# A change to a kernel

A Trainium2 kernel in raw Bass. Each change is traced through the code before it is run; then its result is given, and at the end why.

## The inputs

From the reference program:

~~~python
kernel_name = 'mk_recurrent_d2_jaxref_r8_4e01af'
~~~

The reference program's inputs, by name, type and shape:

~~~text
L0_attn_x: float32 [4, 1024, 128]
L0_attn_W_in: float32 [512, 128]
L0_attn_conv_w: float32 [256, 1, 4]
L0_attn_conv_b: float32 [256]
L0_attn_W_x: float32 [32, 256]
L0_attn_W_dt: float32 [256, 256]
L0_attn_b_dt: float32 [256]
L0_attn_A_log: float32 [16]
L0_attn_D_param: float32 [256]
L0_attn_W_out: float32 [128, 256]
L0_attn_ln_g: float32 [256]
L0_attn_ln_b: float32 [256]
L0_ffn_wg: float32 [128, 8]
L0_ffn_W: float32 [8, 128, 128]
L0_ffn_b: float32 [8, 128]
L1_attn_Wq: float32 [128, 128]
L1_attn_bq: float32 [128]
L1_attn_Wk: float32 [128, 128]
L1_attn_bk: float32 [128]
L1_attn_Wv: float32 [128, 128]
L1_attn_bv: float32 [128]
L1_attn_Wo: float32 [128, 128]
L1_attn_bo: float32 [128]
L1_ffn_gate_w: float32 [128, 8]
L1_ffn_w1: float32 [8, 128, 512]
L1_ffn_w2: float32 [8, 512, 128]
~~~

## The kernel

This version passes the check below. Parts that the changes do not touch are left out, as marked.

~~~python
from contextlib import ExitStack
import numpy as np
import concourse.bass as bass
from concourse import mybir
F32 = mybir.dt.float32
BF16 = mybir.dt.bfloat16
I32 = mybir.dt.int32
ALU = mybir.AluOpType
ACT = mybir.ActivationFunctionType
AX_X = mybir.AxisListType.X
P = 128
B, T, D = 4, 1024, 128
NBLK = T // P
HALF = T // 2
DI, NH2 = 256, 2
NS = 16
TAPS = 4
E = 8
CAP0 = B * T // E
K1 = 2 * T // E
H, HD = 16, 8
HG = 4
HID = 512
EPS = 1e-5
PARTS = 96
ONE_BITS = 29
def mixed_layers(nc, t, out):
    with ExitStack() as ctx:
        def sb(name, shape, dt=F32, stack=ctx):
            return stack.enter_context(nc.sbuf_tensor(name, shape, dt))
        def sem(name):
            return ctx.enter_context(nc.semaphore(name))
        ps = ctx.enter_context(nc.psum_tensor("ps", [P, 8, HALF], F32))
        def banks(b, n, parts=P):
            return ps[0:parts, b:b + n, :].rearrange("p b c -> p (b c)")
        def over(ap, axis, n):
            v = ap.unsqueeze(axis)
            shape = list(v.shape)
            shape[axis] = n
            return v.broadcast_to(shape)
# ... lines 41 to 63 left out
        def sb0(name, shape, dt=F32):
            return sb(name, shape, dt, l0)
# ... lines 66 to 89 left out
        hs = [sb0(f"hs{i}", [P, NH2, T]) for i in range(2)]
        hc = [sb0(f"hc{i}", [P, NH2, T]) for i in range(2)]
        c_sb = [sb0(f"c_sb{i}", [P, T]) for i in range(2)]
# ... lines 93 to 95 left out
        first = sb0("first", [P, NBLK])
# ... lines 97 to 114 left out
        q_op = sb("q_op", [PARTS, H, T], BF16)
        k_op = sb("k_op", [PARTS, H, T], BF16)
        big = [sb(f"big{i}", [P, HG, T]) for i in range(2)]
        v_tok = sb("v_tok", [P, NBLK, P])
        v_grp = sb("v_grp", [P, NBLK, HG, 32])
        top = sb("top", [P, H * NBLK])
        top_parts = sb("top_parts", [P, 3, P], BF16)
        top_rest = sb("top_rest", [P, P])
        o_T = sb("o_T", [P, T])
# ... lines 124 to 141 left out
        flat = [t_[:].rearrange("p h t -> p (h t)") for t_ in big]
# ... lines 143 to 145 left out
        acc = attT
        hid = [flat[0][:, j * T:(j + 1) * T] for j in range(4)]
        gate_sb = [flat[1][:, j * T:(j + 1) * T] for j in range(2)]
        grest = flat[1][0:PARTS, 2 * T:3 * T]
        gmid = flat[1][0:PARTS, 3 * T:3 * T + T // 2].bitcast(BF16)
        weighted = flat[1][:, 3 * T + HALF:4 * T]
        parts_dram = nc.dram_tensor("parts_dram", (2, 3, P, T), BF16, kind="Internal").ap()
        top_dram = nc.dram_tensor("top_dram", (3, H * NBLK, P), BF16, kind="Internal").ap()
        sems = {}
        def S(name):
            if name not in sems:
                sems[name] = sem(name)
            return sems[name]
# ... lines 159 to 166 left out
        N_LOADS = 16 * len(loads)
# ... lines 168 to 173 left out
        HID_AHEAD = 8
        EXP_AHEAD = 5
        TILE = (0, 1, 2, 0, 1, 2, 0, 1)
        LAG = (2, 2, 5, 3, 3, 3, 3, 3)
        conv_b, b_dt, ln_g, ln_b, d_par = (chan[:, i, :] for i in range(5))
        def alone(engine):
            engine.sem_inc(S("passed"), 1)
        block = ctx.enter_context(nc.Block())
        @block.sync
        def _(sp):
# ... lines 184 to 190 left out
            def store_parts(b, i):
                sp.wait_ge(S("qk_parts_ready"), 2 * b + i + 1)
                sp.dma_start(parts_dram[i].rearrange("j p t -> p j t"), qk_parts[i]).then_inc(S("parts_stored"), 16)
            with sp.Fori(0, B) as b:
# ... lines 195 to 199 left out
                for i in range(3):
                    for j in range(3):
                        r = (3 * i + j) * HD
                        sp.dma_start(q_op[r:r + HD], parts_dram[0, i].rearrange("(h d) t -> d h t", d=HD)).then_inc(S("ops_loaded"), 16)
                        sp.dma_start(k_op[r:r + HD], parts_dram[1, j].rearrange("(h d) t -> d h t", d=HD)).then_inc(S("ops_loaded"), 16)
                sp.wait_ge(S("top_parts_ready"), b + 1)
                sp.dma_start(top_dram.rearrange("j r q -> r j q"), top_parts[:]).then_inc(S("top_stored"), 16)
                sp.wait_ge(S("top_stored"), 16 * b + 16)
                sp.dma_start(q_op[72:75], top_dram.rearrange("j (h k) q -> j h (k q)", h=H)).then_inc(S("top_loaded"), 16)
                with sp.Fori(0, E // 2) as e2:
                    for i in range(2):
# ... lines 211 to 218 left out
        def _(pool):
# ... lines 220 to 222 left out
            i.then_inc(S("taps_ready"), 1)
            pool.sem_inc(S("hc_ready"), 2)
            def times_c(i, n):
                pool.wait_ge(S("scanned"), n + 3)
                pool.wait_ge(S("c_ready"), n + 2)
                pool.wait_ge(S("summed"), n + 1)
                nc.gpsimd.tensor_tensor(hc[i][:], hs[i][:], over(c_sb[i][:], 1, NH2),
                                        ALU.mult).then_inc(S("hc_ready"), 1)
            with pool.Fori(0, B) as b:
                pool.wait_ge(S("u1_ready"), b + 1)
                nc.gpsimd.tensor_tensor(hc[0][:], hs[1][:], dA[0][:], ALU.subtract).then_inc(S("lost_ready"), 1)
                with pool.Fori(0, NS // 2) as s2:
                    for i in range(2):
                        times_c(i, b * NS + s2 * 2 + i)
        @block.scalar
        def _(act):
            A = nc.scalar.activation
            act.wait_ge(S("w_loaded"), N_LOADS)
            A(a_exp[:], a_log[:], ACT.Exp).then_inc(S("a_exp_ready"), 1)
            act.sem_inc(S("c_ready"), 1)
            act.wait_ge(S("setup"), 1)
            def decay(i, s, n):
                act.wait_ge(S("scanned"), n + 1)
                act.wait_ge(S("dt_seen"), 1)
                A(dA[i][:, :, 1:], dt_[:, :, 1:], ACT.Exp, scale=a_neg[:, bass.ds(s, 1)]).then_inc(S("decay_ready"), 1)
            def keep_c(i, n):
                act.wait_ge(S("c_ps"), n + 1)
                act.wait_ge(S("hc_ready"), n + 1)
                A(c_sb[i][:], banks(2, 2), ACT.Copy).then_inc(S("c_ready"), 1)
            with act.Fori(0, B) as b:
                act.wait_ge(S("var_ready"), 2 * b + 1)
                A(std[:], mv[:, :, 1], ACT.Sqrt, bias=eps_col[:]).then_inc(S("std_ready"), 1)
                act.wait_ge(S("xnT_ps"), 2 * b + 1)
                A(xnT[:, TAPS - 1:], banks(0, 2), ACT.Copy).then_inc(S("xnT_ready"), 1)
                act.wait_ge(S("z_ps"), b + 1)
                A(zs[:].rearrange("p h t -> p (h t)"), banks(2, 4), ACT.Silu).then_inc(S("zs_ready"), 1)
# ... lines 259 to 291 left out
                act.wait_ge(S("yc_ready"), b + 1)
                A(dA[0][:], hs[1][:], ACT.Square).then_inc(S("sq_ready"), 1)
                act.wait_ge(S("yvar_ps"), b + 1)
                A(c_sb[0][:], banks(2, 2), ACT.Ln, bias=eps_col[:]).then_inc(S("lnvar"), 1)
                act.wait_ge(S("lnvar"), b + 1)
                A(c_sb[1][:], c_sb[0][:], ACT.Exp, scale=-0.5).then_inc(S("yrstd_ready"), 1)
                act.wait_ge(S("yn_ready"), b + 1)
                for h in range(NH2):
# ... lines 300 to 303 left out
                act.wait_ge(S("xnT_ps"), 2 * b + 2)
                A(xnT[:, TAPS - 1:], banks(0, 2), ACT.Copy).then_inc(S("xnT_ready"), 1)
                act.wait_ge(S("lg_ready"), 2 * b + 2)
                A(ex[:], lg[:], ACT.Exp).then_inc(S("ex_ready"), 1)
            act.sem_inc(S("hid_ready"), 2)
            act.sem_inc(S("gate_sb_ready"), 1)
            act.wait_ge(S("w1_loaded"), N_LOADS1)
            with act.Fori(0, B) as b:
                for i in range(2):
                    act.wait_ge(S("rot_ready"), 2 * b + i + 1)
                    A(qk_parts[i][:, 0, :], rot[i][0], ACT.Copy).then_inc(S("qk_part1"), 1)
                for i in range(2):
                    act.wait_ge(S("qk_rest"), 2 * b + i + 1)
                    A(qk_parts[i][:, 1, :], rot[i][1], ACT.Copy).then_inc(S("qk_part2"), 1)
                act.wait_ge(S("top_ps"), b + 1)
                A(top_parts[:, 0, :], ps[:, 0, 0:P], ACT.Copy).then_inc(S("top_part1"), 1)
                act.wait_ge(S("top_rest_ready"), b + 1)
                A(top_parts[:, 1, :], top_rest[:], ACT.Copy).then_inc(S("top_part2"), 1)
                with act.Fori(0, H // HG) as g:
                    with act.Fori(0, NBLK // 2) as k2:
                        for i in range(2):
                            m = b * 32 + g * 8 + k2 * 2 + i
                            act.wait_ge(S("pv_done"), m + 1)
                            for j in range(HG):
                                pos_ = i * HG + j
                                act.wait_ge(S("sT_ps"), m * HG + j + 1)
                                A(big[i][:, j, :], banks(2 * TILE[pos_], 2), ACT.Exp, scale=HD ** -0.5).then_inc(S("exp_done"), 1)
                    act.wait_ge(S("pv_done"), b * 32 + g * 8 + 8 + 2)
                    A(o_T[:], banks(6, 2), ACT.Copy).then_inc(S("o_ready"), 1)
                act.wait_ge(S("attT_ps"), b + 1)
                A(attT[:], banks(0, 2), ACT.Copy).then_inc(S("attT_ready"), 1)
                act.wait_ge(S("s1_ps"), b + 1)
                A(s1T[:], banks(2, 2), ACT.Identity, bias=b_qk[:, 4:5]).then_inc(S("s1_ready"), 1)
                act.wait_ge(S("gpadT_ps"), b + 1)
                A(gparts1[:], banks(0, 2, PARTS), ACT.Copy).then_inc(S("gpart1"), 1)
                act.wait_ge(S("grest_ready"), b + 1)
                A(gparts1[32:64, :], grest[32:64, :], ACT.Copy)
                A(gmid[64:96, :], grest[64:96, :], ACT.Copy).then_inc(S("gpart2"), 1)
                with act.Fori(0, E // 2) as e2:
                    for i in range(2):
                        n = b * E + e2 * 2 + i
                        act.wait_ge(S("gate1_ps"), n + 1)
                        act.wait_ge(S("acc_done"), 2 * n + 2)
                        A(gate_sb[i], banks(0, 2), ACT.Copy).then_inc(S("gate_sb_ready"), 1)
                        for u in range(4):
                            act.wait_ge(S("hid_ps"), 4 * n + u + 1)
                            act.wait_ge(S("hid_used"), 4 * n + u - 3 + HID_AHEAD)
                            A(hid[u], banks(2 + 2 * (u % 2), 2), ACT.Gelu_apprx_tanh).then_inc(S("hid_ready"), 1)
                act.wait_ge(S("acc_done"), 2 * E * b + 2 * E + 4)
                A(acc_bf[:], acc[:], ACT.Copy).then_inc(S("acc_bf_ready"), 1)
                act.wait_ge(S("acc_bf_ready"), b + 1)
                A(silu_bf[:], acc_bf[:], ACT.Silu).then_inc(S("silu_ready"), 1)
        @block.vector
        def _(dve):
            V = nc.vector
# ... lines 359 to 363 left out
            V.memset(gate0[:], 0.0)
            V.memset(taken[:], 0.0)
            dve.wait_ge(S("a_exp_ready"), 1)
            V.tensor_scalar(a_neg[:], a_exp[:], -1.0, None, ALU.mult).then_inc(S("setup"), 1)
            dve.sem_inc(S("scanned"), 2)
            dve.sem_inc(S("b_used"), 1)
            dve.sem_inc(S("parts_ready"), 1)
            dve.sem_inc(S("dt_seen"), 1)
            dve.wait_ge(S("x_loaded"), 16 * B)
            dve.wait_ge(S("w_loaded"), N_LOADS)
            def norm(b, n):
                for k in range(NBLK):
                    i = V.bn_stats(bn[:, k, :], x_all[:, b, k, :])
# ... lines 377 to 389 left out
            def router(b, n, bank, result):
                logits = ps[:, bank, 0:NBLK * E].rearrange("p (k e) -> p k e", e=E)
                dve.wait_ge(S("lg_ps"), n + 1)
                V.tensor_reduce(m8[:], logits, AX_X, ALU.max).then_inc(S("m8_ready"), 1)
                dve.wait_ge(S("m8_ready"), n + 1)
                V.tensor_tensor(lg[:], logits, over(m8[:], 2, E), ALU.subtract).then_inc(S("lg_ready"), 1)
                dve.wait_ge(S("ex_ready"), n + 1)
                V.tensor_reduce(s8[:], ex[:], AX_X, ALU.add).then_inc(S("s8_ready"), 1)
                dve.wait_ge(S("s8_ready"), n + 1)
                V.reciprocal(r8[:], s8[:]).then_inc(S("r8_ready"), 1)
                dve.wait_ge(S("r8_ready"), n + 1)
                V.tensor_tensor(result, ex[:], over(r8[:], 2, E), ALU.mult).then_inc(S("probs_ready"), 1)
                dve.wait_ge(S("probs_ready"), n + 1)
            def remainders(parts, n):
                dve.wait_ge(S("part1"), n + 1)
                dve.wait_ge(S("parts_ready"), n + 1)
                V.tensor_tensor(rest[:], banks(0, 2, PARTS), parts[:], ALU.subtract).then_inc(S("rest_ready"), 1)
                dve.wait_ge(S("rest_ready"), n + 1)
                dve.wait_ge(S("part2"), n + 1)
                V.tensor_tensor(parts[64:96, :], rest[64:96, :], mid[64:96, :], ALU.subtract).then_inc(S("parts_ready"), 1)
            def scan_step(i, n):
                dve.wait_ge(S("b_ps"), n + 1)
                dve.wait_ge(S("hc_ready"), n + 1)
                V.tensor_tensor(hs[i][:], dtx[:], over(banks(0, 2), 1, NH2), ALU.mult).then_inc(S("b_used"), 1)
                dve.wait_ge(S("b_used"), n + 2)
                dve.wait_ge(S("decay_ready"), n + 1)
                h = hs[i][:].rearrange("p h t -> p (h t)")
                V.tensor_tensor_scan(h, dA[i][:].rearrange("p h t -> p (h t)"), h, 0.0,
                                     ALU.mult, ALU.add).then_inc(S("scanned"), 1)
            with dve.Fori(0, B) as b:
                norm(b, 2 * b)
                router(b, 2 * b, 0, probs0[:])
                V.tensor_reduce(pmax[:], probs0[:], AX_X, ALU.max).then_inc(S("pmax_ready"), 1)
                dve.wait_ge(S("pmax_ready"), b + 1)
                V.tensor_tensor(eqw[:], probs0[:], over(pmax[:], 2, E), ALU.is_equal).then_inc(S("eq_ready"), 1)
                dve.wait_ge(S("eq_ready"), b + 1)
                V.tensor_tensor(eqw[:], eqw[:], over(rank_w[:], 1, NBLK), ALU.mult).then_inc(S("eqw_ready"), 1)
                dve.wait_ge(S("eqw_ready"), b + 1)
                V.tensor_reduce(first[:], eqw[:], AX_X, ALU.max).then_inc(S("first_ready"), 1)
                dve.wait_ge(S("first_ready"), b + 1)
                V.tensor_tensor(choice_bf[:], eqw[:], over(first[:], 2, E), ALU.is_equal).then_inc(S("choice_ready"), 1)
                V.tensor_tensor(choice[:], eqw[:], over(first[:], 2, E), ALU.is_equal).then_inc(S("choice_f32_ready"), 1)
                dve.wait_ge(S("pos_ps"), b + 1)
                V.tensor_tensor(pos[:], ps[:, 6, 0:NBLK * E].rearrange("p (k e) -> p k e", e=E),
                                over(taken[:], 1, NBLK), ALU.add).then_inc(S("pos_ready"), 1)
                dve.wait_ge(S("pos_ready"), b + 1)
                dve.wait_ge(S("choice_f32_ready"), b + 1)
                V.scalar_tensor_tensor(kept[:], pos[:], float(CAP0), choice[:], ALU.is_lt, ALU.mult).then_inc(S("kept_ready"), 1)
                V.tensor_tensor(taken[:], taken[:], ps[:, 7, 0:E], ALU.add)
                dve.wait_ge(S("kept_ready"), b + 1)
# ... lines 440 to 447 left out
                dve.wait_ge(S("u_ready"), b + 1)
                V.tensor_scalar(hs[1][:], dA[0][:], 1.0, -1.0, ALU.add, ALU.add).then_inc(S("u1_ready"), 1)
                remainders(gparts, 2 * b + 1)
                dve.wait_ge(S("ln_ready"), b + 1)
                V.tensor_tensor(hs[0][:], hs[0][:], dA[1][:], ALU.add).then_inc(S("relu_ln_ready"), 1)
                dve.wait_ge(S("lost_ready"), b + 1)
                dve.wait_ge(S("relu_ln_ready"), b + 1)
                for i in range(2):
                    V.memset(dA[i][:, :, 0:1], 0.0)
                V.tensor_tensor(dt_[:], hs[0][:], hc[0][:], ALU.subtract).then_inc(S("dt_ready"), 1)
                dve.wait_ge(S("dt_ready"), b + 1)
                V.tensor_tensor(dtx[:], dt_[:], xc[:], ALU.mult).then_inc(S("dtx_ready"), 1)
                for e in range(E):
                    dve.wait_ge(S("gate_ps"), b * E + e + 1)
                    dve.wait_ge(S("ffn_done"), b * E + e + 1)
                    V.tensor_tensor(xg[e % 2][:], xnT[:, TAPS - 1:], banks(2 + 2 * (e % 2), 2), ALU.mult).then_inc(S("xg_ready"), 1)
                with dve.Fori(0, NS // 2) as s2:
                    for i in range(2):
                        scan_step(i, b * NS + s2 * 2 + i)
                dve.wait_ge(S("ymean_ps"), b + 1)
                V.tensor_tensor(hs[1][:], hs[0][:], over(banks(0, 2), 1, NH2), ALU.subtract).then_inc(S("yc_ready"), 1)
                dve.wait_ge(S("yc_ready"), b + 1)
                dve.wait_ge(S("yrstd_ready"), b + 1)
                V.tensor_tensor(hc[0][:], hs[1][:], over(c_sb[1][:], 1, NH2), ALU.mult).then_inc(S("yn_ready"), 1)
                dve.wait_ge(S("yg_ready"), b + 1)
                for h in range(NH2):
                    i = V.scalar_tensor_tensor(hc[0][:, h, :], xc[:, h, :], d_par[:, h:h + 1], hc[1][:, h, :], ALU.mult, ALU.add)
                i.then_inc(S("yd_ready"), 1)
                dve.wait_ge(S("yd_ready"), b + 1)
                V.tensor_tensor(hc[1][:], hc[0][:], zs[:], ALU.mult).then_inc(S("mix_ready"), 1)
                dve.wait_ge(S("s0_ps"), b + 1)
                V.tensor_tensor(c_sb[0][:], s_gT[:], banks(0, 2), ALU.mult).then_inc(S("sg_ready"), 1)
                dve.wait_ge(S("sgT_ps"), b + 1)
                V.tensor_tensor(x_all[:, b].rearrange("p k d -> p (k d)"), x_all[:, b].rearrange("p k d -> p (k d)"),
# ... lines 482 to 490 left out
            V.memset(bit[:], 1 << ONE_BITS)
            V.memset(gpad[:], 0.0)
            V.memset(v_grp[:], 0.0).then_inc(S("setup1"), 1)
            dve.wait_ge(S("setup1"), 1)
            V.memset(v_grp[:, :, :, HD:HD + 1], 1.0).then_inc(S("setup1"), 1)
            dve.sem_inc(S("top_done"), 4)
            dve.sem_inc(S("acc_done"), 4)
            dve.sem_inc(S("thr_step"), 1)
            def by_block(ap):
                return over(ap, 2, NBLK)
            with dve.Fori(0, ONE_BITS + 1) as i:
                dve.wait_ge(S("thr_step"), i + 1)
                V.tensor_tensor(cand[:], thr[:], bit[:], ALU.bitwise_or).then_inc(S("cand_ready"), 1)
# ... lines 504 to 506 left out
                V.scalar_tensor_tensor(step[:], ps[:, 0, 0:B * E].rearrange("p (b e) -> p b e", e=E), float(K1), bit[:],
                                       ALU.is_ge, ALU.mult).then_inc(S("step_ready"), 1)
                dve.wait_ge(S("step_ready"), i + 1)
                V.tensor_scalar(bit[:], bit[:], 1, None, ALU.logical_shift_right)
# ... lines 511 to 515 left out
            V.tensor_scalar(need[:], ps[:, 0, 0:B * E].rearrange("p (b e) -> p b e", e=E), -1.0, float(K1),
                            ALU.mult, ALU.add).then_inc(S("need_ready"), 1)
            dve.wait_ge(S("need_ready"), 1)
            V.tensor_tensor(picked[:], ps[:, 1, 0:B * NBLK * E].rearrange("p (b k e) -> p b k e", b=B, e=E),
                            by_block(need[:]), ALU.is_lt).then_inc(S("need_ready"), 1)
            dve.wait_ge(S("need_ready"), 2)
            V.tensor_tensor(picked[:], picked[:], at_thr[:], ALU.mult).then_inc(S("need_ready"), 1)
            dve.wait_ge(S("need_ready"), 3)
            V.tensor_tensor(picked[:], picked[:], over_thr[:], ALU.add).then_inc(S("need_ready"), 1)
            dve.wait_ge(S("need_ready"), 4)
            V.tensor_tensor(gate1[:], picked[:], probs[:], ALU.mult).then_inc(S("need_ready"), 1)
            dve.wait_ge(S("need_ready"), 5)
            dve.wait_ge(S("w1_loaded"), N_LOADS1)
            with dve.Fori(0, B) as b:
                V.tensor_scalar(xT[:], xn1T_all[:, b, :], 1.0, None, ALU.mult).then_inc(S("xT_ready"), 1)
                for i in range(2):
                    dve.wait_ge(S("qk_ps"), 2 * b + i + 1)
                    V.scalar_tensor_tensor(rot[i][0], banks(4 * i, 2), b_qk[:, 2 * i:2 * i + 1], cos[:], ALU.add, ALU.mult)
                    V.scalar_tensor_tensor(rot[i][1], banks(4 * i + 2, 2), b_qk[:, 2 * i + 1:2 * i + 2], sin[:],
                                           ALU.add, ALU.mult).then_inc(S("halves_ready"), 1)
                    dve.wait_ge(S("halves_ready"), 2 * b + i + 1)
                    V.tensor_tensor(rot[i][0], rot[i][0], rot[i][1], ALU.add).then_inc(S("rot_ready"), 1)
# ... lines 538 to 544 left out
                    V.tensor_tensor(qk_parts[i][:, 2, :], rot[i][1], qk_parts[i][:, 1, :], ALU.subtract).then_inc(S("qk_parts_ready"), 1)
                dve.wait_ge(S("v_ps"), b + 1)
                V.tensor_tensor(v_tok[:], banks(0, 2).rearrange("p (k c) -> p k c", k=NBLK), over(b_v[:], 1, NBLK),
                                ALU.add).then_inc(S("v_ready"), 1)
                with dve.Fori(0, H) as h:
                    for k in range(NBLK):
                        dve.wait_ge(S("s_ps"), b * P + h * NBLK + k + 1)
                        V.tensor_reduce(top[:, bass.ds(h * NBLK + k, 1)], banks(2 * (k % 4), 2), AX_X, ALU.max).then_inc(S("top_done"), 1)
                dve.wait_ge(S("top_part1"), b + 1)
                V.tensor_tensor(top_rest[:], ps[:, 0, 0:P], top_parts[:, 0, :], ALU.subtract).then_inc(S("top_rest_ready"), 1)
                dve.wait_ge(S("top_rest_ready"), b + 1)
                dve.wait_ge(S("top_part2"), b + 1)
                V.tensor_tensor(top_parts[:, 2, :], top_rest[:], top_parts[:, 1, :], ALU.subtract).then_inc(S("top_parts_ready"), 1)
                dve.wait_ge(S("v_ready"), b + 1)
                alone(dve)
                with dve.Fori(0, H // HG) as g:
                    ng = b * 4 + g
                    dve.wait_ge(S("pv_done"), ng * 8 + 2)
                    V.tensor_scalar(v_grp[:, :, :, 0:HD],
                                    v_tok[:, :, bass.ds(g * HG * HD, HG * HD)].rearrange("p k (j d) -> p k j d", j=HG),
                                    1.0, None, ALU.mult).then_inc(S("v_grp_ready"), 1)
                    dve.wait_ge(S("o_ps"), ng + 1)
                    o = banks(0, 2).rearrange("p (k j c) -> p k j c", k=NBLK, j=HG)
                    V.reciprocal(rsum[:], o[:, :, :, HD]).then_inc(S("rsum_ready"), 1)
                    dve.wait_ge(S("rsum_ready"), ng + 1)
                    V.tensor_tensor(att[:, :, bass.ds(g * HG * HD, HG * HD)].rearrange("p k (j d) -> p k j d", j=HG),
                                    o[:, :, :, 0:HD], over(rsum[:], 3, HD), ALU.mult).then_inc(S("att_ready"), 1)
                for i in range(3):
                    j = V.tensor_scalar(gpad[:, :, 32 * i:32 * i + E], gate1[:, b], 1.0, None, ALU.mult)
                j.then_inc(S("gpad_ready"), 1)
                dve.wait_ge(S("gpart1"), b + 1)
                V.tensor_tensor(grest, banks(0, 2, PARTS), gparts1[:], ALU.subtract).then_inc(S("grest_ready"), 1)
                dve.wait_ge(S("grest_ready"), b + 1)
                dve.wait_ge(S("gpart2"), b + 1)
# ... lines 579 to 582 left out
                with dve.Fori(0, E // 2) as e2:
                    for i in range(2):
                        n = b * E + e2 * 2 + i
                        dve.wait_ge(S("gate_sb_ready"), n + 2)
                        for c in range(2):
                            cs = slice(c * HALF, (c + 1) * HALF)
                            dve.wait_ge(S("hid_used"), 4 * n + 2 * c + 2 + HID_AHEAD)
                            dve.wait_ge(S("acc_done"), 2 * n + c + 4)
                            V.tensor_tensor(weighted, ps[:, 6 + c, :], gate_sb[i][:, cs], ALU.mult).then_inc(S("weighted_ready"), 1)
                            dve.wait_ge(S("weighted_ready"), 2 * n + c + 1)
                            V.tensor_tensor(acc[:, cs], acc[:, cs], weighted, ALU.add).then_inc(S("acc_done"), 1)
                dve.wait_ge(S("silu_ready"), b + 1)
                dve.wait_ge(S("s1_ready"), b + 1)
                V.tensor_tensor(o_T[:], s1T[:], silu_bf[:], ALU.mult).then_inc(S("sg1_ready"), 1)
                dve.wait_ge(S("sg1_ps"), b + 1)
                xb = x_all[:, b].rearrange("p k d -> p (k d)")
                V.tensor_tensor(xb, xb, banks(0, 2), ALU.add).then_inc(S("out_ready"), 1)
        @block.tensor
        def _(pe):
            M = nc.tensor.matmul
# ... lines 603 to 605 left out
            pe.sem_inc(S("summed"), 2)
            pe.sem_inc(S("ffn_done"), 2)
            cols = [slice(c * HALF, (c + 1) * HALF) for c in range(2)]
            def turn(src, bank):
                for k in range(NBLK):
                    i = nc.tensor.transpose(ps[:, bank + k // 4, (k % 4) * P:(k % 4 + 1) * P], src(k), ident[:])
                return i
            def logits(wg, bank):
                for k in range(NBLK):
                    i = M(ps[:, bank, k * E:(k + 1) * E], xnT[:, TAPS - 1 + k * P:TAPS - 1 + (k + 1) * P], wg[:],
                          start=True, stop=True)
                i.then_inc(S("lg_ps"), 1)
            def spread(s, bank, done):
                for c in range(2):
                    i = M(ps[:, bank + c, :], pick[:, s, :], bc[:, cols[c]], start=True, stop=True)
                i.then_inc(S(done), 1)
            def steps_bc(s, n):
                pe.wait_ge(S("b_used"), n + 1)
                spread(s, 0, "b_ps")
                pe.wait_ge(S("c_ready"), n + 1)
                spread(s + NS, 2, "c_ps")
            def sum_states(i, n):
                pe.wait_ge(S("hc_ready"), n + 3)
                for h in range(NH2):
                    for c in range(2):
                        m = M(ps[:, 4 + 2 * h + c, :], ident[:], hc[i][:, h, cols[c]], start=False, stop=False,
                              skip_group_check=True)
                m.then_inc(S("summed"), 1)
            with pe.Fori(0, B) as b:
                pe.wait_ge(S("xn_ready"), 2 * b + 1)
                turn(lambda k: xn[:, k, :], 0).then_inc(S("xnT_ps"), 1)
                pe.wait_ge(S("xnT_ready"), 2 * b + 1)
                for h in range(NH2):
# ... lines 639 to 683 left out
                def gate_out(e):
                    if e >= 2:
                        pe.wait_ge(S("xg_ready"), b * E + e - 1)
                    for c in range(2):
                        i = M(ps[:, 2 + 2 * (e % 2) + c, :], pick[:, e, :], gparts[:, cols[c]], start=True, stop=True)
                    i.then_inc(S("gate_ps"), 1)
# ... lines 690 to 698 left out
                pe.wait_ge(S("s_g_ready"), b + 1)
                for k in range(4):
                    M(ps[:, 4 + k, :], zeros_bf[:, 0:P], zeros_bf[:], start=True, stop=False, skip_group_check=True)
                n0 = b * NS
                steps_bc(0, n0)
                steps_bc(1, n0 + 1)
                sum_states(0, n0)
                with pe.Fori(1, NS // 2) as s2:
                    for i in range(2):
                        steps_bc(s2 * 2 + i, n0 + s2 * 2 + i)
                        sum_states(1 - i, n0 + s2 * 2 + i - 1)
                sum_states(1, n0 + NS - 1)
                for src, bank, ready, done in ((hs[0], 0, "y_ready", "ymean_ps"), (dA[0], 2, "sq_ready", "yvar_ps")):
                    pe.wait_ge(S(ready), b + 1)
                    for c in range(2):
                        for k in range(NH2):
                            i = M(ps[:, bank + c, :], mean_w[:], src[:, k, cols[c]], start=(k == 0), stop=(k == NH2 - 1))
# ... lines 716 to 721 left out
                pe.wait_ge(S("sg_ready"), b + 1)
                turn(lambda k: c_sb[0][:, k * P:(k + 1) * P], 2).then_inc(S("sgT_ps"), 1)
                pe.wait_ge(S("xn_ready"), 2 * b + 2)
                turn(lambda k: xn[:, k, :], 0).then_inc(S("xnT_ps"), 1)
                pe.wait_ge(S("xnT_ready"), 2 * b + 2)
                pe.wait_ge(S("x1_ready"), b + 1)
                logits(wg1, 2)
            def count(what, bank):
                for k in range(NBLK):
                    i = M(ps[:, bank, 0:B * E].rearrange("p (b e) -> p b e", e=E), ones_bf[:], what[:, :, k, :],
                          start=(k == 0), stop=(k == NBLK - 1))
                return i
# ... lines 734 to 747 left out
            pe.sem_inc(S("pv_done"), 2)
            pe.sem_inc(S("exp_done"), EXP_AHEAD)
            pe.sem_inc(S("hid_used"), HID_AHEAD)
            with pe.Fori(0, B) as b:
# ... lines 752 to 765 left out
                with pe.Fori(0, H) as h:
                    for k in range(NBLK):
                        pe.wait_ge(S("top_done"), b * P + h * NBLK + k + 1)
                        for c in range(2):
                            m = M(ps[:, 2 * (k % 4) + c, :], q_op[:, h, k * P:(k + 1) * P], k_op[:, h, cols[c]],
                                  start=True, stop=True)
                        m.then_inc(S("s_ps"), 1)
                pe.wait_ge(S("top_done"), b * P + P + 4)
                nc.tensor.transpose(ps[:, 0, 0:P], top[:], ident[:]).then_inc(S("top_ps"), 1)
                pe.wait_ge(S("top_loaded"), 16 * b + 16)
                alone(pe)
                with pe.Fori(0, H // HG) as g:
                    ng = b * 4 + g
                    def scores(k, i):
                        for j in range(HG):
                            pos_ = i * HG + j
                            pe.wait_ge(S("exp_done"), (ng * 8 + k) * HG + j + 1 - LAG[pos_] + EXP_AHEAD)
                            for c in range(2):
                                m = M(ps[:, 2 * TILE[pos_] + c, :], k_op[:, g * HG + j, k * P:(k + 1) * P],
                                      q_op[:, g * HG + j, cols[c]], start=True, stop=True)
                            m.then_inc(S("sT_ps"), 1)
                    def sum_values(k, i):
                        pe.wait_ge(S("exp_done"), (ng * 8 + k) * HG + HG + EXP_AHEAD)
                        for c in range(2):
                            for j in range(HG):
                                m = M(ps[32 * j:32 * j + 32, 6 + c, :], v_grp[:, k, j, :], big[i][:, j, cols[c]],
                                      start=False, stop=False, skip_group_check=True)
                        m.then_inc(S("pv_done"), 1)
                    pe.wait_ge(S("v_grp_ready"), ng + 1)
                    for c in range(2):
                        M(ps[:, 6 + c, :], zeros_bf[:, 0:P], zeros_bf[:], start=True, stop=False, skip_group_check=True)
                    scores(0, 0)
                    for k in range(1, NBLK):
                        scores(k, k % 2)
                        sum_values(k - 1, (k - 1) % 2)
                    sum_values(NBLK - 1, 1)
                    pe.wait_ge(S("o_ready"), ng + 1)
                    turn(lambda k: o_T[:, k * P:(k + 1) * P], 0).then_inc(S("o_ps"), 1)
                    pe.wait_ge(S("att_ready"), ng + 1)
                turn(lambda k: att[:, k, :], 0).then_inc(S("attT_ps"), 1)
                pe.wait_ge(S("attT_ready"), b + 1)
                for c in range(2):
                    m = M(ps[:, 2 + c, :], w_o[:], attT[:, cols[c]], start=True, stop=True)
                m.then_inc(S("s1_ps"), 1)
                pe.wait_ge(S("gpad_ready"), b + 1)
# ... lines 811 to 818 left out
                    def hidden(i, u):
                        pe.wait_ge(S("hid_ready"), 4 * (n2 + i) + u + 1 - 2 + 2)
                        for q in range(2):
                            m = M(ps[:, 2 + 2 * (u % 2) + q, :], w1[i][:, (2 * (u % 2) + q) * P:(2 * (u % 2) + q + 1) * P],
                                  xT[:, cols[u // 2]], start=True, stop=True)
                        m.then_inc(S("hid_ps"), 1)
                    def down(i, u):
                        pe.wait_ge(S("hid_ready"), 4 * (n2 + i) + u + 1 + 2)
                        if u % 2 == 0:
                            pe.wait_ge(S("acc_done"), 2 * (n2 + i) + u // 2 + 3)
                        for q in range(2):
                            m = M(ps[:, 6 + u // 2, :], w2[i][:, 2 * (u % 2) + q, :], hid[u][:, cols[q]],
                                  start=(u % 2 == 0 and q == 0), stop=(u % 2 == 1 and q == 1))
                        m.then_inc(S("hid_used"), 1)
# ... lines 833 to 847 left out
def rotary_tables():
    inv = (np.float32(1.0) / np.float32(10000.0) ** (np.arange(0, HD, 2, dtype=np.float32) / np.float32(HD)))
    angle = np.arange(T, dtype=np.float32)[None, :] * inv[:, None].astype(np.float32)
    angle = np.tile(np.concatenate([angle, angle]), (H, 1)).astype(np.float32)
    sign = np.where(np.arange(P) % 2 == 0, -1.0, 1.0).astype(np.float32)[:, None]
    return {"cos": np.cos(angle), "sin": sign * np.sin(angle)}
def host_constants():
# ... lines 855 to 860 left out
    return {
# ... lines 862 to 867 left out
        "rank_w": np.tile(np.arange(E, 0, -1, dtype=np.float32), (P, 1)),
    }
def kernel(**inputs):
# ... lines 871 to 873 left out
    def halves(w):
        return w.reshape(2, P, -1).transpose(1, 0, 2)
# ... lines 876 to 904 left out
    aps = {k[3:]: nc.dram_tensor(k, v.shape, mybir.dt.from_np(v.dtype), kind="ExternalInput").ap()
           for k, v in arrays.items()}
    out = nc.dram_tensor("out", (B, T, D), F32, kind="ExternalOutput").ap()
# ... lines 908 to 911 left out
~~~

## The check

Each version is built for the chip and then run in the instruction-level simulator with its race detector on. The run must end, and the outputs must be finite and agree with the reference within bounds. A version can fail by a data race, a semaphore race, a deadlock, NaN or inf, wrong values, a read of memory that it has not written, or a refusal by the build. The simulator fills memory that was never written with NaN and refuses most reads of bytes that still belong to an earlier tile.

## Change 1, to the kernel above

~~~diff
--- before.py
+++ after.py
@@ -23,6 +23,7 @@
 HID = 512
 EPS = 1e-5
 PARTS = 96
+LOWEST = float(np.finfo(np.float32).min)
 ONE_BITS = 29
 def mixed_layers(nc, t, out):
     with ExitStack() as ctx:
@@ -149,6 +150,8 @@
         grest = flat[1][0:PARTS, 2 * T:3 * T]
         gmid = flat[1][0:PARTS, 3 * T:3 * T + T // 2].bitcast(BF16)
         weighted = flat[1][:, 3 * T + HALF:4 * T]
+        top_run = [flat[i][:, 0:T].rearrange("p (k t) -> p k t", k=2) for i in range(2)]
+        half_sb = [flat[i][:, 7 * HALF:8 * HALF] for i in range(2)]
         parts_dram = nc.dram_tensor("parts_dram", (2, 3, P, T), BF16, kind="Internal").ap()
         top_dram = nc.dram_tensor("top_dram", (3, H * NBLK, P), BF16, kind="Internal").ap()
         sems = {}
@@ -226,8 +229,7 @@
                 pool.wait_ge(S("scanned"), n + 3)
                 pool.wait_ge(S("c_ready"), n + 2)
                 pool.wait_ge(S("summed"), n + 1)
-                nc.gpsimd.tensor_tensor(hc[i][:], hs[i][:], over(c_sb[i][:], 1, NH2),
-                                        ALU.mult).then_inc(S("hc_ready"), 1)
+                nc.gpsimd.tensor_tensor(hc[i][:, 1], hs[i][:, 1], c_sb[i][:], ALU.mult).then_inc(S("hc_ready"), 1)
             with pool.Fori(0, B) as b:
                 pool.wait_ge(S("u1_ready"), b + 1)
                 nc.gpsimd.tensor_tensor(hc[0][:], hs[1][:], dA[0][:], ALU.subtract).then_inc(S("lost_ready"), 1)
@@ -315,21 +317,37 @@
                 for i in range(2):
                     act.wait_ge(S("qk_rest"), 2 * b + i + 1)
                     A(qk_parts[i][:, 1, :], rot[i][1], ACT.Copy).then_inc(S("qk_part2"), 1)
+                with act.Fori(0, H) as h:
+                    for k in range(NBLK):
+                        n = b * P + h * NBLK + k
+                        act.wait_ge(S("s_ps"), n + 1)
+                        act.wait_ge(S("top_done"), n + 3)
+                        A(half_sb[k % 2], ps[:, 2 * (k % 4) + 1, :], ACT.Copy).then_inc(S("s_half"), 1)
                 act.wait_ge(S("top_ps"), b + 1)
                 A(top_parts[:, 0, :], ps[:, 0, 0:P], ACT.Copy).then_inc(S("top_part1"), 1)
                 act.wait_ge(S("top_rest_ready"), b + 1)
                 A(top_parts[:, 1, :], top_rest[:], ACT.Copy).then_inc(S("top_part2"), 1)
-                with act.Fori(0, H // HG) as g:
-                    with act.Fori(0, NBLK // 2) as k2:
+                def exps(i, m):
+                    act.wait_ge(S("pv_done"), m + 1)
+                    for j in range(HG):
+                        act.wait_ge(S("sT_ps"), m * HG + j + 1)
+                        A(big[i][:, j, :], banks(2 * TILE[i * HG + j], 2), ACT.Exp, scale=HD ** -0.5).then_inc(S("exp_done"), 1)
+                def keep_o(ng):
+                    act.wait_ge(S("pv_done"), ng * 8 + 8 + 2)
+                    A(o_T[:], banks(6, 2), ACT.Copy).then_inc(S("o_ready"), 1)
+                def exp_group(g, first=False):
+                    m0 = (b * 4 + g) * 8
+                    exps(0, m0)
+                    if not first:
+                        keep_o(b * 4 + g - 1)
+                    exps(1, m0 + 1)
+                    with act.Fori(1, NBLK // 2) as k2:
                         for i in range(2):
-                            m = b * 32 + g * 8 + k2 * 2 + i
-                            act.wait_ge(S("pv_done"), m + 1)
-                            for j in range(HG):
-                                pos_ = i * HG + j
-                                act.wait_ge(S("sT_ps"), m * HG + j + 1)
-                                A(big[i][:, j, :], banks(2 * TILE[pos_], 2), ACT.Exp, scale=HD ** -0.5).then_inc(S("exp_done"), 1)
-                    act.wait_ge(S("pv_done"), b * 32 + g * 8 + 8 + 2)
-                    A(o_T[:], banks(6, 2), ACT.Copy).then_inc(S("o_ready"), 1)
+                            exps(i, m0 + k2 * 2 + i)
+                exp_group(0, first=True)
+                with act.Fori(1, H // HG) as g:
+                    exp_group(g)
+                keep_o(b * 4 + 3)
                 act.wait_ge(S("attT_ps"), b + 1)
                 A(attT[:], banks(0, 2), ACT.Copy).then_inc(S("attT_ready"), 1)
                 act.wait_ge(S("s1_ps"), b + 1)
@@ -367,6 +385,7 @@
             V.tensor_scalar(a_neg[:], a_exp[:], -1.0, None, ALU.mult).then_inc(S("setup"), 1)
             dve.sem_inc(S("scanned"), 2)
             dve.sem_inc(S("b_used"), 1)
+            dve.sem_inc(S("c_used"), 1)
             dve.sem_inc(S("parts_ready"), 1)
             dve.sem_inc(S("dt_seen"), 1)
             dve.wait_ge(S("x_loaded"), 16 * B)
@@ -407,10 +426,18 @@
                 dve.wait_ge(S("rest_ready"), n + 1)
                 dve.wait_ge(S("part2"), n + 1)
                 V.tensor_tensor(parts[64:96, :], rest[64:96, :], mid[64:96, :], ALU.subtract).then_inc(S("parts_ready"), 1)
-            def scan_step(i, n):
+            def times_c(i, n):
+                dve.wait_ge(S("c_ready"), n + 2)
+                dve.wait_ge(S("summed"), n + 1)
+                dve.wait_ge(S("scanned"), n + 3)
+                V.tensor_tensor(hc[i][:, 0], hs[i][:, 0], banks(2, 2), ALU.mult).then_inc(S("c_used"), 1)
+            def scan_step(i, n, first=False):
                 dve.wait_ge(S("b_ps"), n + 1)
                 dve.wait_ge(S("hc_ready"), n + 1)
+                dve.wait_ge(S("c_used"), n)
                 V.tensor_tensor(hs[i][:], dtx[:], over(banks(0, 2), 1, NH2), ALU.mult).then_inc(S("b_used"), 1)
+                if not first:
+                    times_c(1 - i, n - 1)
                 dve.wait_ge(S("b_used"), n + 2)
                 dve.wait_ge(S("decay_ready"), n + 1)
                 h = hs[i][:].rearrange("p h t -> p (h t)")
@@ -461,9 +488,12 @@
                     dve.wait_ge(S("gate_ps"), b * E + e + 1)
                     dve.wait_ge(S("ffn_done"), b * E + e + 1)
                     V.tensor_tensor(xg[e % 2][:], xnT[:, TAPS - 1:], banks(2 + 2 * (e % 2), 2), ALU.mult).then_inc(S("xg_ready"), 1)
-                with dve.Fori(0, NS // 2) as s2:
+                scan_step(0, b * NS, first=True)
+                scan_step(1, b * NS + 1)
+                with dve.Fori(1, NS // 2) as s2:
                     for i in range(2):
                         scan_step(i, b * NS + s2 * 2 + i)
+                times_c(1, b * NS + NS - 1)
                 dve.wait_ge(S("ymean_ps"), b + 1)
                 V.tensor_tensor(hs[1][:], hs[0][:], over(banks(0, 2), 1, NH2), ALU.subtract).then_inc(S("yc_ready"), 1)
                 dve.wait_ge(S("yc_ready"), b + 1)
@@ -494,6 +524,7 @@
             dve.wait_ge(S("setup1"), 1)
             V.memset(v_grp[:, :, :, HD:HD + 1], 1.0).then_inc(S("setup1"), 1)
             dve.sem_inc(S("top_done"), 4)
+            dve.sem_inc(S("top_out"), 2)
             dve.sem_inc(S("acc_done"), 4)
             dve.sem_inc(S("thr_step"), 1)
             def by_block(ap):
@@ -548,27 +579,40 @@
                                 ALU.add).then_inc(S("v_ready"), 1)
                 with dve.Fori(0, H) as h:
                     for k in range(NBLK):
-                        dve.wait_ge(S("s_ps"), b * P + h * NBLK + k + 1)
-                        V.tensor_reduce(top[:, bass.ds(h * NBLK + k, 1)], banks(2 * (k % 4), 2), AX_X, ALU.max).then_inc(S("top_done"), 1)
+                        n = b * P + h * NBLK + k
+                        dve.wait_ge(S("s_half"), n + 1)
+                        if k % 2 == 0:
+                            dve.wait_ge(S("top_out"), b * 64 + h * 4 + k // 2 + 1)
+                        V.tensor_tensor_scan(top_run[k // 2 % 2][:, k % 2, :], half_sb[k % 2], ps[:, 2 * (k % 4), :], LOWEST,
+                                             ALU.max, ALU.max).then_inc(S("top_done"), 1)
+                        if k % 2:
+                            dve.wait_ge(S("top_done"), n + 5)
+                            V.tensor_scalar(top[:, bass.ds(h * NBLK + k - 1, 2)], top_run[k // 2 % 2][:, :, HALF - 1], 1.0,
+                                            None, ALU.mult).then_inc(S("top_out"), 1)
                 dve.wait_ge(S("top_part1"), b + 1)
                 V.tensor_tensor(top_rest[:], ps[:, 0, 0:P], top_parts[:, 0, :], ALU.subtract).then_inc(S("top_rest_ready"), 1)
                 dve.wait_ge(S("top_rest_ready"), b + 1)
                 dve.wait_ge(S("top_part2"), b + 1)
                 V.tensor_tensor(top_parts[:, 2, :], top_rest[:], top_parts[:, 1, :], ALU.subtract).then_inc(S("top_parts_ready"), 1)
                 dve.wait_ge(S("v_ready"), b + 1)
-                alone(dve)
-                with dve.Fori(0, H // HG) as g:
-                    ng = b * 4 + g
-                    dve.wait_ge(S("pv_done"), ng * 8 + 2)
+                def group_v(g):
+                    dve.wait_ge(S("pv_done"), (b * 4 + g) * 8 + 2)
                     V.tensor_scalar(v_grp[:, :, :, 0:HD],
                                     v_tok[:, :, bass.ds(g * HG * HD, HG * HD)].rearrange("p k (j d) -> p k j d", j=HG),
                                     1.0, None, ALU.mult).then_inc(S("v_grp_ready"), 1)
+                def divide(g):
+                    ng = b * 4 + g
                     dve.wait_ge(S("o_ps"), ng + 1)
-                    o = banks(0, 2).rearrange("p (k j c) -> p k j c", k=NBLK, j=HG)
+                    o = banks(6, 2).rearrange("p (k j c) -> p k j c", k=NBLK, j=HG)
                     V.reciprocal(rsum[:], o[:, :, :, HD]).then_inc(S("rsum_ready"), 1)
                     dve.wait_ge(S("rsum_ready"), ng + 1)
                     V.tensor_tensor(att[:, :, bass.ds(g * HG * HD, HG * HD)].rearrange("p k (j d) -> p k j d", j=HG),
                                     o[:, :, :, 0:HD], over(rsum[:], 3, HD), ALU.mult).then_inc(S("att_ready"), 1)
+                group_v(0)
+                with dve.Fori(1, H // HG) as g:
+                    group_v(g)
+                    divide(g - 1)
+                divide(3)
                 for i in range(3):
                     j = V.tensor_scalar(gpad[:, :, 32 * i:32 * i + E], gate1[:, b], 1.0, None, ALU.mult)
                 j.then_inc(S("gpad_ready"), 1)
@@ -623,9 +667,11 @@
                 pe.wait_ge(S("b_used"), n + 1)
                 spread(s, 0, "b_ps")
                 pe.wait_ge(S("c_ready"), n + 1)
+                pe.wait_ge(S("c_used"), n + 1)
                 spread(s + NS, 2, "c_ps")
             def sum_states(i, n):
                 pe.wait_ge(S("hc_ready"), n + 3)
+                pe.wait_ge(S("c_used"), n + 2)
                 for h in range(NH2):
                     for c in range(2):
                         m = M(ps[:, 4 + 2 * h + c, :], ident[:], hc[i][:, h, cols[c]], start=False, stop=False,
@@ -702,11 +748,11 @@
                 n0 = b * NS
                 steps_bc(0, n0)
                 steps_bc(1, n0 + 1)
-                sum_states(0, n0)
                 with pe.Fori(1, NS // 2) as s2:
                     for i in range(2):
                         steps_bc(s2 * 2 + i, n0 + s2 * 2 + i)
-                        sum_states(1 - i, n0 + s2 * 2 + i - 1)
+                        sum_states(i, n0 + s2 * 2 + i - 2)
+                sum_states(0, n0 + NS - 2)
                 sum_states(1, n0 + NS - 1)
                 for src, bank, ready, done in ((hs[0], 0, "y_ready", "ymean_ps"), (dA[0], 2, "sq_ready", "yvar_ps")):
                     pe.wait_ge(S(ready), b + 1)
@@ -770,38 +816,49 @@
                             m = M(ps[:, 2 * (k % 4) + c, :], q_op[:, h, k * P:(k + 1) * P], k_op[:, h, cols[c]],
                                   start=True, stop=True)
                         m.then_inc(S("s_ps"), 1)
-                pe.wait_ge(S("top_done"), b * P + P + 4)
+                pe.wait_ge(S("top_out"), b * 64 + 64 + 2)
                 nc.tensor.transpose(ps[:, 0, 0:P], top[:], ident[:]).then_inc(S("top_ps"), 1)
                 pe.wait_ge(S("top_loaded"), 16 * b + 16)
-                alone(pe)
-                with pe.Fori(0, H // HG) as g:
-                    ng = b * 4 + g
-                    def scores(k, i):
+                def scores(g, k):
+                    i = k % 2
+                    for j in range(HG):
+                        n = ((b * 4 + g) * 8 + k) * HG + j
+                        pe.wait_ge(S("exp_done"), n + 1 - LAG[i * HG + j] + EXP_AHEAD)
+                        for c in range(2):
+                            m = M(ps[:, 2 * TILE[i * HG + j] + c, :], k_op[:, g * HG + j, k * P:(k + 1) * P],
+                                  q_op[:, g * HG + j, cols[c]], start=True, stop=True)
+                        m.then_inc(S("sT_ps"), 1)
+                def sum_values(g, k):
+                    pe.wait_ge(S("exp_done"), ((b * 4 + g) * 8 + k) * HG + HG + EXP_AHEAD)
+                    for c in range(2):
                         for j in range(HG):
-                            pos_ = i * HG + j
-                            pe.wait_ge(S("exp_done"), (ng * 8 + k) * HG + j + 1 - LAG[pos_] + EXP_AHEAD)
-                            for c in range(2):
-                                m = M(ps[:, 2 * TILE[pos_] + c, :], k_op[:, g * HG + j, k * P:(k + 1) * P],
-                                      q_op[:, g * HG + j, cols[c]], start=True, stop=True)
-                            m.then_inc(S("sT_ps"), 1)
-                    def sum_values(k, i):
-                        pe.wait_ge(S("exp_done"), (ng * 8 + k) * HG + HG + EXP_AHEAD)
-                        for c in range(2):
-                            for j in range(HG):
-                                m = M(ps[32 * j:32 * j + 32, 6 + c, :], v_grp[:, k, j, :], big[i][:, j, cols[c]],
-                                      start=False, stop=False, skip_group_check=True)
-                        m.then_inc(S("pv_done"), 1)
-                    pe.wait_ge(S("v_grp_ready"), ng + 1)
+                            m = M(ps[32 * j:32 * j + 32, 6 + c, :], v_grp[:, k, j, :], big[k % 2][:, j, cols[c]],
+                                  start=False, stop=False, skip_group_check=True)
+                    m.then_inc(S("pv_done"), 1)
+                def turn_o(g):
+                    pe.wait_ge(S("o_ready"), b * 4 + g + 1)
+                    turn(lambda k: o_T[:, k * P:(k + 1) * P], 6).then_inc(S("o_ps"), 1)
+                    pe.wait_ge(S("att_ready"), b * 4 + g + 1)
+                def score_group(g, first=False):
+                    scores(g, 0)
+                    if not first:
+                        sum_values(g - 1, NBLK - 1)
+                    scores(g, 1)
+                    if not first:
+                        turn_o(g - 1)
+                    pe.wait_ge(S("v_grp_ready"), b * 4 + g + 1)
                     for c in range(2):
                         M(ps[:, 6 + c, :], zeros_bf[:, 0:P], zeros_bf[:], start=True, stop=False, skip_group_check=True)
-                    scores(0, 0)
-                    for k in range(1, NBLK):
-                        scores(k, k % 2)
-                        sum_values(k - 1, (k - 1) % 2)
-                    sum_values(NBLK - 1, 1)
-                    pe.wait_ge(S("o_ready"), ng + 1)
-                    turn(lambda k: o_T[:, k * P:(k + 1) * P], 0).then_inc(S("o_ps"), 1)
-                    pe.wait_ge(S("att_ready"), ng + 1)
+                    sum_values(g, 0)
+                    for k in range(2, NBLK):
+                        scores(g, k)
+                        sum_values(g, k - 1)
+                score_group(0, first=True)
+                with pe.Fori(1, H // HG) as g:
+                    score_group(g)
+                sum_values(H // HG - 1, NBLK - 1)
+                turn_o(H // HG - 1)
+                pe.wait_ge(S("exp_done"), (b + 1) * P + EXP_AHEAD)
                 turn(lambda k: att[:, k, :], 0).then_inc(S("attT_ps"), 1)
                 pe.wait_ge(S("attT_ready"), b + 1)
                 for c in range(2):
~~~

### Trace

1. The hunks, in order.
 - `LOWEST`: a finite float32 minimum.
 - `top_run[i]` views `flat[i]` columns 0..1023 as [P,2,512]; `half_sb[i]` views columns 3584..4095.
 - Pool `times_c` now writes only `hc[i][:, 1]`.
 - ACT gains the `half_sb` copies (`s_half`) and reordered exps with `keep_o` moved into the next group.
 - DVE gains `c_used`, its own `times_c` on `hc[i][:, 0]` from banks 2-3, and peeled scan steps.
 - DVE maxima become a scan plus a pair copy (`top_done`, `top_out`).
 - DVE attention splits into `group_v`/`divide`, the latter on banks 6-7. `alone` goes from DVE and PE.
 - PE gains `c_used` waits, sums two steps late, a `top_out` wait, and pipelined groups with `turn_o` into banks 6-7.

2. Scan counts. `c_used` starts at 1 and gains one per DVE `times_c`. `steps_bc(n)` waits `c_used >= n+1`, so products 0..n-1 are finished before banks 2-3 are rewritten. The product waits `c_ready >= n+2`; with one seed this means `keep_c(n)` has finished reading those banks, so ACT and DVE do not meet there. The bank claim closes on both sides.

3. `hs[i]` and `hc[i]`. `scan_step(n)` overwrites `hs[i]`, last read by the two products n-2. `hc_ready >= n+1` (seed 2) covers pool n-2, and `c_used >= n` covers DVE n-2. The DVE product waits `scanned >= n+3` (seed 2, scans 0..n), which is the explicit wait a same-engine read after write needs. It also waits `summed >= n+1`, so sum n-2, the last reader of `hc[i]`, is done. `sum_states(n)` waits `hc_ready >= n+3` and `c_used >= n+2`, so both halves are present.

4. Can the scan deadlock? Batch start, n0:
 - `steps_bc(n0+1)` issues the b spread first, then waits `c_used >= n0+2`.
 - That product sits in `scan_step(1, n0+1)` after a multiply needing only `b_ps` and older counts. It needs `summed >= n0+1`; n0 old sums plus 2 satisfy it.
 - For n0+3, the c spread waits product n0+2, which needs `summed >= n0+3`, meaning sum n0. PE issued that sum after `steps_bc(n0+2)`.
 
 In general product n-1 needs sum n-3, already issued before `steps_bc(n)`. The end: the loop gives sums 0..13, then 14 and 15. `times_c(1, n0+15)` needs sum 13, also issued. Sum 15 waits `c_used >= n0+17`, which is 1 plus all n0+16 products. No cycle appears. ACT's decay and `keep_c` calls are in lines left out, but scan n-1 needs its own multiply, product n-2 and decay n-1, none of them waiting on the c spread of n.

5. After the scan. `hs[1]` is rewritten after `ymean_ps`, which PE raises after sum 15, hence after both products. Bank 2 for `yvar_ps` follows the same PE wait on `c_used`. `hc[0]` was filled by Pool as the lost part, read into `dt_` after `lost_ready`, and only then overwritten by products.

6. Maxima, semantics. The existing scan call shows state = (data0 op0 state) op1 data1. With max and max from `LOWEST`, element 511 holds the maximum of both 512-column halves. One input is SBUF and one PSUM, which respects the Trainium skill's limit of one PSUM tensor input for VectorE. The pair copy reads `top_run[..][:, :, HALF - 1]`, shape [P,2], into a two-column slice of `top`.

7. Maxima, ordering. ACT tile n waits `s_ps >= n+1` and `top_done >= n+3`; seed 4 means scans 0..n-2 are finished, freeing `half_sb[k % 2]`. DVE waits `s_half >= n+1`. ACT reads odd bank 2(k%4)+1 while DVE reads the even bank, so there is no collision. PE waits `top_done >= n+1`, i.e. scan n-4, which itself waited for ACT copy n-4; both banks are free. For a pair p the wait is `top_out >= p+1` with seed 2, so p-2 is copied out before its slot is overwritten; 16 heads times 4 gives the 64 per batch. The odd trip waits `top_done >= n+5`, seed 4 plus n+1 scans. The transpose waits 64b+66, all pairs. A first trip (n=0) waits `top_done >= 3` against 4, and `top_out >= 1` against 2: it starts.

8. Does aliasing `flat` hurt? Where `rot` lives is in lines left out. If it is in `flat`, ACT's first copy still follows `s_ps`, whose operands were loaded after DVE's final remainder, and DVE's first scan follows `s_half`, after ACT's rot reads. Later `exps` overwrite the views only after `sT_ps`, which PE raises after its `top_out` wait. `weighted` and `hid[3]` of the previous batch were consumed before the new `s_ps`.

9. Attention, group boundary at g=1 (m0 = 8 in batch 0). PE order: scores(0,7), sum 6, scores(1,0), sum 7, scores(1,1), turn_o(0), zeroing, sum 8.
 - ACT `exps(0, 8)` waits `pv_done >= 9`, seed 2, so sums 0..6: issued.
 - scores(1,0) j=3 has lag 3 and needs that group's first exp, which is available from j=0's score.
 - Sum 7 needs the exps of tile 7, ahead in ACT order.
 - `keep_o(0)` waits `pv_done >= 10`, sums 0..7: sum 7 precedes scores(1,1).
 - scores(1,1) j=3 needs `exps(1, 9)` j=0, after `keep_o`; that exp waits `pv_done >= 10`, met.
 - DVE does `group_v(1)` (`pv_done >= 10`), then `divide(0)` on `o_ps`. PE then gets `att_ready` and `v_grp_ready >= 2`.
 
 The wait graph is acyclic.

10. Banks 6-7. Transposes follow `o_ready`, after ACT's read; zeroing follows `att_ready`, after DVE's reads. The zeroing matmul has `start=True` over all 128 partitions and 512 columns, clearing the written bits the transposes set, so accumulation starts from zero. Group 0's zeroing follows the maxima's use of these banks through `top_out`. ACT's `keep_o` overwrites `o_T` only after the next group's final sum, behind the earlier transposes in PE order.

11. LAG and the final transpose. Tile repeats are at distances 2,2,5,3,3,3,3,3, matching `LAG` across groups now that bank 0 is no longer borrowed. The last transpose into banks 0-1 waits `exp_done >= 128(b+1)+5`, all exps; its count 4*8*4 = 128 agrees with P.

12. Removed pieces. `alone` only incremented `passed`; no printed line waits on it. The `top_loaded` wait remains before the first scores, and also covers DVE's reading of bank 0 for `top_rest`. `divide(g - 1)` indexes 0..64 plus 32, inside 128.

13. Weighing. No fault was met. The riskiest new access is the DVE read of banks 2-3 in `times_c`, closed by PE's `pe.wait_ge(S("c_used"), n + 1)` and the `c_ready` wait. Residual risk lies in the unseen ACT scan order and aliases. The forecast is a pass.

Verdict before the run: it passes the check (chance of passing: 85 in 100).

### Result

The version passed the check.

## Why change 1 passed

A near version failed with a data race:

~~~text
PsumBankConflict: PSUM bank conflict (core 0): DVE READ(ps) and the earlier Activation READ(ps) both use PSUM bank 2, partitions 0-31, and nothing orders them: the earlier instruction is Activation instruction #21 and engine DVE is only synchronized with Activation instructions through #20.
Prior Instruction I-313 : ACT Activation wait:S[hc_ready]>=R[Activation_tmp_302] out=[dt.float32@c_sb0_set:[[1024, 128], [1, 1024]]] in=[dt.float32@ps_set+1024:[[4096, 128], [1, 1024]], 0, 1, 0] func=ActivationFunctionType.Copy  update:S[c_ready]++1
[cut]
~~~

From that version to this one:

~~~diff
--- before.py
+++ after.py
@@ -428,5 +428,5 @@
                 V.tensor_tensor(parts[64:96, :], rest[64:96, :], mid[64:96, :], ALU.subtract).then_inc(S("parts_ready"), 1)
             def times_c(i, n):
-                dve.wait_ge(S("c_ps"), n + 1)
+                dve.wait_ge(S("c_ready"), n + 2)
                 dve.wait_ge(S("summed"), n + 1)
                 dve.wait_ge(S("scanned"), n + 3)
~~~

The riskiest spot is the new DVE read of banks 2-3 in `times_c`: `V.tensor_tensor(hc[i][:, 0], hs[i][:, 0], banks(2, 2), ALU.mult)`. ACT reads the same banks in `keep_c`: `A(c_sb[i][:], banks(2, 2), ACT.Copy).then_inc(S("c_ready"), 1)`. The PSUM page states that two engines on one bank and quadrant collide, reads against reads included, so the two reads need an order.

`dve.wait_ge(S("c_ready"), n + 2)` gives it. ACT seeds `c_ready` with 1, so n+2 is met only after `keep_c(n)` has completed its copy. PE's `pe.wait_ge(S("c_used"), n + 1)` guards the other side: the banks are not rewritten before the DVE products through n-1 are done.

The near version waited `c_ps >= n + 1` instead. That count says PE has written the banks, and it releases ACT and DVE together. The message shows exactly this: a DVE read of `ps` against an Activation copy from `ps_set+1024` (element 1024 is bank 2) that updates `c_ready`, with DVE synchronized only through Activation #20 while the copy is #21. The other waits, `summed` and `scanned`, do not imply that this copy is finished.

On a chip. No chip run of this version is shown, and a pass in the simulator leaves that open.

The trace in hindsight. Step 2 decided it: it named the `c_ready >= n+2` wait as what keeps ACT and DVE apart on banks 2-3, which is the line the near version lacked. Steps 4 and 8 rested partly on left-out lines: the ACT scan loop's calls of decay and `keep_c`, and the place of `rot`. The pass settles those doubts for the simulator only. Recounted: 64 pairs per batch (16 heads, 4 pairs), 128 exps per batch (4 groups, 8 tiles, 4 heads), seeds 1 for `c_ready` and `c_used`, 2 for `top_out`, 4 for `top_done`.

To carry over. When a second engine starts reading a PSUM bank that another engine also reads, check that the waits order one read after the other, not merely both after the producer's write, since two reads of one bank and quadrant that nothing orders collide.
